# Sequence mixer followed by a top-2 mixture-of-experts block with shared expert

A Trainium2 kernel in raw Bass, and a series of changes to it. Each change is traced through the code, then its result is given.

The kernel runs five stages in turn: weight splitting, a sequence mixer with routing, a plan of expert groups, the routed experts, and `combine`. Each stage gives every engine it uses its own instruction queue and orders the queues only by semaphores, some of which are raised at the start so that the first waits pass. `combine` walks NC = 8 chunks of four 128-row tiles: the tensor engine transposes rows of `n_rows` and computes the shared expert, the scalar engine scales and applies Silu, and the vector engine mixes in the gathered expert rows, normalises and adds `x1`. `n_rows`, `x1`, `ye`, `acc` and `mv` have two halves chosen by chunk parity, while `ve`, `rs` and the transposed operands have one copy. The sync queue loads `n_rows` and `x1` and stores the result; the pool gathers expert rows and computes the inverse roots.

## The inputs

The reference program's inputs, by name, type and shape:

~~~text
L0_attn_x: float32 [4, 1024, 256]
L0_attn_w1: float32 [256, 256]
L0_attn_w2: float32 [256, 256]
L0_attn_w3: float32 [256, 256]
L0_attn_conv_w: float32 [256, 1, 3]
L0_attn_conv_b: float32 [256]
L0_attn_A_w: float32 [512, 256]
L0_attn_A_b: float32 [512]
L0_attn_B_w: float32 [512, 256]
L0_attn_B_b: float32 [512]
L0_attn_C_w: float32 [256, 512]
L0_attn_C_b: float32 [256]
L0_attn_D_w: float32 [256, 256]
L0_attn_D_b: float32 [256]
L0_attn_dl_w: float32 [512, 256]
L0_attn_dl_b: float32 [512]
L0_ffn_ln_gamma: float32 [256]
L0_ffn_ln_beta: float32 [256]
L0_ffn_router_w: float32 [256, 8]
L0_ffn_gate_up_w: float32 [8, 256, 2048]
L0_ffn_down_w: float32 [8, 1024, 256]
L0_ffn_shared_gate_up_w: float32 [256, 512]
L0_ffn_shared_down_w: float32 [256, 256]
~~~

## The kernel

This version passes the check below. Parts that the changes do not touch are left out, as marked.

~~~python
import concourse.bass as bass
from concourse import mybir
from contextlib import ExitStack
F32 = mybir.dt.float32
F32R = mybir.dt.float32r
I32 = mybir.dt.int32
ALU = mybir.AluOpType
ACT = mybir.ActivationFunctionType
AX = mybir.AxisListType
P = 128
B, L, D, H = 4, 1024, 256, 512
E, F, FS, K = 8, 1024, 256, 2
T = B * L
DC, HC, FC, SC = D // P, H // P, F // P, FS // P
HALF = 512
HT = HALF // P
LT = L // P
TT = T // P
EPS = 1e-5
CLIP = 10.0
EXP_CAP = 1e9
W1_AT, DL_AT, A_AT, B_AT = 0, DC * D, DC * (D + H), DC * (D + 2 * H)
C_AT = DC * (D + 3 * H)
DD_AT = C_AT + HC * D
W2_AT, W3_AT = DD_AT + DC * D, DD_AT + 2 * DC * D
RT_AT = W3_AT + DC * D
W_COLS = RT_AT + DC * E
SGU_AT, SDN_AT = 0, DC * 2 * FS
S_COLS = SDN_AT + SC * D
V_CW, V_CB = 0, 3 * DC
V_AB = V_CB + DC
V_BB, V_DLB = V_AB + HC, V_AB + 2 * HC
V_CDB = V_DLB + HC
V_G, V_BE = V_CDB + 2 * DC, V_CDB + 3 * DC
V_COLS = V_BE + DC
def split_weights(nc, weights, consts, w_hi, w_lo, vec, ident, ident_r, zeros, ones, neg_half, eps):
    with ExitStack() as ctx:
        raw = ctx.enter_context(nc.sbuf_tensor("raw_w", [P, W_COLS], F32))
        loaded = [ctx.enter_context(nc.semaphore(f"prep_loaded{i}")) for i in range(len(weights))]
        vec_loaded = ctx.enter_context(nc.semaphore("vec_loaded"))
        hi_ready = ctx.enter_context(nc.semaphore("prep_hi"))
        lo_ready = ctx.enter_context(nc.semaphore("prep_lo"))
        made = ctx.enter_context(nc.semaphore("consts_made"))
# ... lines 44 to 48 left out
        def _(sp):
            for n, (r, hi, lo, at, src, chunks) in enumerate(parts):
                width = src.shape[1]
                sp.dma_start(r[:, at:at + chunks * width].rearrange("p (c n) -> p c n", c=chunks),
                             src.rearrange("(c p) n -> p c n", p=P)).then_inc(loaded[n], 16)
            sp.dma_start(vec[:, :], consts).then_inc(vec_loaded, 16)
            sp.wait_ge(vec_loaded, 16)
        @block.scalar
        def _(act):
            for n, (r, hi, lo, at, src, chunks) in enumerate(parts):
                cols = chunks * src.shape[1]
                act.wait_ge(loaded[n], 16)
                nc.scalar.activation(hi[:, at:at + cols], r[:, at:at + cols], ACT.Copy).then_inc(hi_ready, 1)
            act.wait_ge(made, 3)
            nc.scalar.activation(ident_r[:, :], ident[:, :], ACT.Copy)
        @block.vector
        def _(dve):
            nc.vector.memset(zeros[:, :], 0.0)
            nc.vector.memset(ones[:, :], 1.0)
            nc.vector.memset(neg_half[:, :], -0.5)
            nc.vector.memset(eps[:, :], EPS)
            for n, (r, hi, lo, at, src, chunks) in enumerate(parts):
                cols = chunks * src.shape[1]
                dve.wait_ge(hi_ready, n + 1)
                nc.vector.tensor_tensor(lo[:, at:at + cols], r[:, at:at + cols], hi[:, at:at + cols],
                                        ALU.subtract).then_inc(lo_ready, 1)
            dve.wait_ge(lo_ready, len(parts))
        @block.gpsimd
        def _(pool):
            nc.gpsimd.memset(ident[:, :], 0.0).then_inc(made, 1)
            pool.wait_ge(made, 1)
            nc.gpsimd.affine_select(out=ident[:, :], in_=ident[:, :], compare_op=ALU.not_equal, fill=1.0,
                                    base=0, pattern=[[-1, P]], channel_multiplier=1).then_inc(made, 2)
def mixer(nc, x, xs_dram, x1_dram, n_dram, pick, val, slot_f, fill, w_hi, w_lo, vec, ident, ident_r, zeros, ones, neg_half, eps):
    with ExitStack() as ctx:
        def sb(name, shape, dt=F32):
            return ctx.enter_context(nc.sbuf_tensor(name, shape, dt))
        def sem(name):
            return ctx.enter_context(nc.semaphore(name))
# ... lines 88 to 141 left out
        banks = [ctx.enter_context(nc.psum_tensor(f"bank{i}", [P, HALF], F32)) for i in range(8)]
# ... lines 143 to 168 left out
        LINKS = 20 + 2 * K
        UNITS = [(half, j) for half in range(2) for j in range(HC)]
        NU = len(UNITS)
        HH = ((h_hi, h_lo), (xt_hi[:, :, :].rearrange("p c (a l) -> p (c a) l", l=HALF),
                             xt_lo[:, :, :].rearrange("p c (a l) -> p (c a) l", l=HALF)))
        S_BANKS = ((6, 7), (4, 5))
        U_BANKS = (0, 1, 2, 3)
        BESIDE_A = [([(1, 1)], []), ([], [(0, 9)]), ([], [(0, 10)]), ([], [(0, 11)]),
                    ([], [(1, 2), (1, 3)]), ([], [(1, 4), (1, 5)])]
        BESIDE_C = [[(1, 6)], [(1, 7)], [(1, 8)], [(1, 9)], [(1, 10)], [(1, 11)],
                    [(0, 1), (0, 2)], [(0, 3), (0, 4)], [(0, 5), (0, 6)], [(0, 7), (0, 8)]]
        def run(eng, a_stage, c_step, d_stage):
            def turn(b, first):
                for a in range(6):
                    if not first:
                        for half, d in BESIDE_A[a][0]:
                            d_stage(b * 2 - 2 + half, half, d)
                    a_stage(b, a)
                    if not first:
                        for half, d in BESIDE_A[a][1]:
                            d_stage(b * 2 - 2 + half, half, d)
                for n in range(NU + 2):
                    c_step(b, n)
                    for half, d in BESIDE_C[n]:
                        if half == 0:
                            d_stage(b * 2, 0, d)
                        elif not first:
                            d_stage(b * 2 - 1, 1, d)
# ... lines 197 to 201 left out
        def W(hi_lo, at, c, width, lo=0, n=P):
            return hi_lo[:, at + c * width + lo:at + c * width + lo + n]
        @block.sync
        def _(sp):
            def load_x(b):
                sp.dma_start(x_in[:, :, :], x[b, :, :].rearrange("(t p) d -> p t d", p=P)).then_inc(x_loaded, 16)
            def passed(semaphore, value):
                sp.wait_ge(semaphore, value)
                sp.sem_inc(sp_seen, 1)
            def half_dmas(b, half):
                k = b * 2 + half
                rows = slice(half * HALF, (half + 1) * HALF)
                passed(x1_stored, k * 16 + 16)
                passed(n2_ready, k + 1)
                sp.dma_start(xr[:, :, :], x[b, rows, :].rearrange("(t p) d -> p t d", p=P)).then_inc(xr_loaded, 16)
                passed(x1_ready, k + 1)
                sp.dma_start(x1_dram[b, rows, :].rearrange("(t p) d -> p t d", p=P), xr[:, :, :]).then_inc(x1_stored, 16)
                passed(n2_ready, k + 2)
                sp.dma_start(n_dram[b, rows, :].rearrange("(t p) d -> p t d", p=P), n2[:, :, :]).then_inc(n_stored, 16)
            load_x(0)
            with sp.Fori(1, B) as b:
                passed(t1_done, b * 4)
                load_x(b)
                for half in range(2):
                    half_dmas(b - 1, half)
            for half in range(2):
                half_dmas(B - 1, half)
            sp.wait_ge(x1_stored, 16 + 32 * B)
            sp.wait_ge(n_stored, 16 + 32 * B)
        @block.tensor
        def _(pe):
            def product(out, hi, lo, x_hi, x_lo, first, last):
                nc.tensor.matmul(out, hi, x_hi, start=first, stop=False)
                nc.tensor.matmul(out, hi, x_lo, start=False, stop=False)
                return nc.tensor.matmul(out, lo, x_hi, start=False, stop=last)
# ... lines 237 to 286 left out
            def d_stage(k, half, d):
# ... lines 288 to 347 left out
                if d == 10:
# ... lines 349 to 351 left out
                    nc.tensor.matmul(banks[6][:, 0:E], before[:, :], count[:, :], start=True, stop=True)
                    nc.tensor.matmul(banks[6][:, E:2 * E], ones[:, 0:P], count[:, :], start=True, stop=True).then_inc(counts_done, 1)
            run(pe, a_stage, c_step, d_stage)
        @block.scalar
# ... lines 356 to 434 left out
        def _(dve):
# ... lines 436 to 444 left out
            def a_stage(b, a):
                if a == 0:
                    dve.wait_ge(x_loaded, b * 16 + 16)
                    moments(lambda t: x_in[:, t, :], st, mv, LT, a_order, b * 3 + 1, mv_ready)
                    dve.wait_ge(mv_ready, b + 1)
                    dve.wait_ge(rs_ready, b + 1)
                    for t in range(LT):
                        i = nc.vector.tensor_scalar(x_in[:, t, :], x_in[:, t, :], mv[:, t, 0:1], rs[:, t:t + 1],
# ... lines 453 to 553 left out
                def link(i, n):
                    i.then_inc(route_steps, 1)
                    dve.wait_ge(route_steps, k * LINKS + n + 2)
                def wide(v):
                    return v.unsqueeze(2).to_broadcast([P, HT, E])
# ... lines 559 to 617 left out
        def _(pool):
# ... lines 619 to 625 left out
            def a_stage(b, a):
                if a == 0:
                    pool.wait_ge(mv_ready, b + 1)
                    chain(pool_a, b, [(ve[:, :], mv[:, :, 1], eps[:, 0:LT], ALU.add),
                                      (rs[:, :], ve[:, :], neg_half[:, 0:LT], ALU.pow)]).then_inc(rs_ready, 1)
            def c_step(b, n):
                if n >= 2:
# ... lines 633 to 644 left out
            def d_stage(k, half, d):
                if d == 5:
                    pool.wait_ge(mv2_ready, k + 1)
                    chain(pool_d, k * 7, [(ve2[:, :], mv2[:, 0:HT, 1], eps[:, 0:HT], ALU.add),
                                          (rs2[:, :], ve2[:, :], neg_half[:, 0:HT], ALU.pow)]).then_inc(rs2_ready, 1)
                if d == 6:
                    var = mv2[:, HT:2 * HT, 1]
# ... lines 652 to 659 left out
                if d == 11:
                    pool.wait_ge(slots_ready, k + 2)
                    pool.sem_inc(pool_seen, 1)
                    for t in range(HT):
                        for m in range(K):
                            nc.gpsimd.indirect_dma_start(
                                out=xs_dram, out_offset=bass.IndirectOffsetOnAxis(ap=slot_now[:, t, m:m + 1], axis=0),
                                in_=n2[:, t, :], in_offset=None).then_inc(scattered, 16)
            nc.gpsimd.memset(before[:, :], 1.0).then_inc(before_set, 1)
            pool.wait_ge(before_set, 1)
            nc.gpsimd.affine_select(out=before[:, :], in_=before[:, :], compare_op=ALU.is_gt, fill=0.0,
                                    base=0, pattern=[[1, P]], channel_multiplier=-1).then_inc(before_made, 1)
            pool.sem_inc(h_lo_ready, 2)
            pool.sem_inc(s_done, 2)
            pool.sem_inc(w3_done, 4)
            pool.sem_inc(x1_stored, 16)
            pool.sem_inc(n_stored, 16)
            run(pool, a_stage, c_step, d_stage)
            pool.wait_ge(scattered, 2 * B * 16 * HT * K)
G = 384
GT = G // P
NG = (T * K + E * (G - 1)) // G
CW = 4 * P + D
MAXG = T // G + 1
CAP = T + G
TC = 4
NC = TT // TC
def token_rows(dram):
    return dram.rearrange("b l d -> (b l) d").rearrange("(c t p) d -> c p t d", t=TC, p=P)
def plan(nc, shared, s_hi, s_lo, xs_dram, pick, val, slot_f, fill, slot, weight, group_expert, group_row, zeros):
    with ExitStack() as ctx:
        def sb(name, shape, dt=F32):
            return ctx.enter_context(nc.sbuf_tensor(name, shape, dt))
        def sem(name):
            return ctx.enter_context(nc.semaphore(name))
# ... lines 695 to 713 left out
        steps, ends_ready, ends_cleared = sem("plan_steps"), sem("ends_ready"), sem("ends_cleared")
        loaded = [sem(f"shared_loaded{i}") for i in range(len(shared))]
        s_hi_ready = sem("shared_hi")
        block = ctx.enter_context(nc.Block())
        @block.sync
        def _(sp):
            for n, (at, src, chunks) in enumerate(shared):
                sp.dma_start(raw_s[:, at:at + chunks * src.shape[1]].rearrange("p (c n) -> p c n", c=chunks),
                             src.rearrange("(c p) n -> p c n", p=P)).then_inc(loaded[n], 16)
            sp.wait_ge(ends_ready, 1)
            for e in range(E):
                row = sp.value_load(end_row[0:1, e:e + 1], min_val=e * CAP, max_val=e * CAP + T)
                sp.dma_start(xs_dram[bass.ds(row, G), :].rearrange("(p m) d -> p (m d)", p=P),
                             zeros[:, 0:GT * D]).then_inc(ends_cleared, 16)
            sp.wait_ge(ends_cleared, 16 * E)
        @block.scalar
        def _(act):
            for n, (at, src, chunks) in enumerate(shared):
                cols = slice(at, at + chunks * src.shape[1])
                act.wait_ge(loaded[n], 16)
                nc.scalar.activation(s_hi[:, cols], raw_s[:, cols], ACT.Copy).then_inc(s_hi_ready, 1)
        @block.gpsimd
        def _(pool):
            for n, (at, src, chunks) in enumerate(shared):
                cols = slice(at, at + chunks * src.shape[1])
                pool.wait_ge(s_hi_ready, n + 1)
                nc.gpsimd.tensor_tensor(s_lo[:, cols], raw_s[:, cols], s_hi[:, cols], ALU.subtract)
        @block.vector
        def _(dve):
            n = [0]
            def link(i):
                n[0] += 1
                i.then_inc(steps, 1)
                dve.wait_ge(steps, n[0])
# ... lines 748 to 791 left out
def experts(nc, w_e, xs_dram, y_dram, group_expert, group_row, vec, ident):
    with ExitStack() as ctx:
        def sb(name, shape, dt=F32):
            return ctx.enter_context(nc.sbuf_tensor(name, shape, dt))
        def sem(name):
            return ctx.enter_context(nc.semaphore(name))
        RAW, RING, AHEAD, LAG = 4, FC, 5, 2
# ... lines 799 to 809 left out
        gate_ps = [ctx.enter_context(nc.psum_tensor(f"gate_ps{i}", [P, 512], F32)) for i in range(2)]
        up_ps = [ctx.enter_context(nc.psum_tensor(f"up_ps{i}", [P, 512], F32)) for i in range(2)]
        x_ps = ctx.enter_context(nc.psum_tensor("x_ps", [P, 512], F32))
        down_ps = [ctx.enter_context(nc.psum_tensor(f"down_ps{i}", [P, 512], F32)) for i in range(GT)]
# ... lines 814 to 821 left out
        block = ctx.enter_context(nc.Block())
        def groups(eng, turn):
            turn(0, 0)
            with eng.Fori(0, (NG - 1) // 2) as i:
                for k in range(2):
                    turn(i * 2 + 1 + k, 1 - k)
        assert NG % 2 == 1
        @block.sync
        def _(sp):
            def load_rows(g, par):
                row = sp.value_load(group_row[0:1, bass.ds(g, 1)], min_val=0, max_val=E * CAP - G)
                sp.dma_start(rows[:, par, :, :], xs_dram[bass.ds(row, G), :].rearrange("(t p) d -> p t d", p=P)
                             ).then_inc(rows_loaded[par], 16)
            def load_chunk(g, f, e):
                sp.wait_ge(lo_ready, g * FC + f + 1)
                sp.dma_start(raw[:, f % RAW, :], w_e[e, f, :, :]).then_inc(loaded[f % RAW], 16)
            def store_y(g, par):
                sp.wait_ge(y_ready, g + 2 + 1)
                sp.dma_start(y_dram.rearrange("(g t p) d -> g p t d", t=GT, p=P)[g, :, :, :], y[:, par, :, :]
                             ).then_inc(y_stored[par], 16)
            def expert_of(g):
                return sp.value_load(group_expert[0:1, bass.ds(g, 1)], min_val=0, max_val=E - 1)
            def turn(g, par):
                e = expert_of(g)
                for f in range(FC):
                    load_chunk(g, f, e)
                    if f == 0:
                        if not (isinstance(g, int) and g == 0):
                            sp.wait_ge(x_turned, g * DC)
                        load_rows(g + 1, 1 - par)
            load_rows(0, 0)
            turn(0, 0)
            turn(1, 1)
            turn(2, 0)
            with sp.Fori(0, (NG - 3) // 2) as i:
                for k in range(2):
                    g = i * 2 + 3 + k
                    store_y(g - 3, 0 if k == 0 else 1)
                    turn(g, 1 - k)
            e = expert_of(NG)
            for f in range(AHEAD):
                load_chunk(NG, f, e)
            for g in range(NG - 3, NG):
                store_y(g, g % 2)
            sp.wait_ge(y_stored[0], 16 + 16 * ((NG + 1) // 2))
            sp.wait_ge(y_stored[1], 16 + 16 * (NG // 2))
        @block.tensor
        def _(pe):
            def turn_rows(g, par, c):
                if c == 0:
                    pe.wait_ge(rows_loaded[par], (g_half(g, par)) * 16 + 16)
                pe.wait_ge(x_f_ready, g * DC + c + 1)
                for t in range(GT):
                    i = nc.tensor.transpose(x_ps[:, t * P:(t + 1) * P], rows[:, par, t, c * P:(c + 1) * P], ident[:, :])
                i.then_inc(x_turned, 1)
            def gate_up(g, par, f):
                pe.wait_ge(lo_ready, g * FC + f + 1 + RAW)
                if f == 0:
                    pe.wait_ge(x_lo_ready, g * DC + DC)
                pe.wait_ge(h_ready, g * FC + f + 1)
                for ps, at, done in ((gate_ps, 0, gate_done), (up_ps, 2 * P, up_done)):
                    out = ps[f % 2][:, 0:G]
                    for c in range(DC):
                        cols = slice(at + c * P, at + (c + 1) * P)
                        nc.tensor.matmul(out, e_hi[:, f, cols], xg_hi[:, par, c, :], start=c == 0, stop=False)
                        nc.tensor.matmul(out, e_hi[:, f, cols], xg_lo[:, par, c, :], start=False, stop=False)
                        i = nc.tensor.matmul(out, e_lo[:, f, cols], xg_hi[:, par, c, :], start=False, stop=c == DC - 1)
                    i.then_inc(done, 1)
            def down(g, f):
                pe.wait_ge(h_lo_ready, g * FC + f + 1)
                if f == 0:
                    pe.wait_ge(y_ready, g + 2)
                for t in range(GT):
                    toks = slice(t * P, (t + 1) * P)
                    out = down_ps[t][:, 0:D]
                    nc.tensor.matmul(out, hg_hi[:, f % 4, toks], e_hi[:, f, 4 * P:CW], start=f == 0, stop=False)
                    nc.tensor.matmul(out, hg_hi[:, f % 4, toks], e_lo[:, f, 4 * P:CW], start=False, stop=False)
                    i = nc.tensor.matmul(out, hg_lo[:, f % 4, toks], e_hi[:, f, 4 * P:CW], start=False, stop=f == FC - 1)
                i.then_inc(down_done, 1)
            def turn(g, par):
                for f in range(FC):
                    gate_up(g, par, f)
                    if f >= LAG:
                        down(g, f - LAG)
                    elif not (isinstance(g, int) and g == 0):
                        down(g - 1, FC + f - LAG)
                    if f in (2, 4):
                        turn_rows(g + 1, 1 - par, (f - 2) // 2)
            for c in range(DC):
                turn_rows(0, 0, c)
            groups(pe, turn)
            for f in range(FC - LAG, FC):
                down(NG - 1, f)
        @block.scalar
        def _(act):
            def split(g, f):
                act.wait_ge(loaded[f % RAW], (g * (FC // RAW) + f // RAW) * 16 + 16)
                act.wait_ge(down_done, g * FC + f + 1)
                nc.scalar.activation(e_hi[:, f, :], raw[:, f % RAW, :], ACT.Copy).then_inc(hi_ready, 1)
            def rows_hi(g, par, c):
                act.wait_ge(x_turned, g * DC + c + 1)
                nc.scalar.activation(xg_hi[:, par, c, :], x_ps[:, 0:G], ACT.Identity,
                                     bias=vec[:, V_BE + c:V_BE + c + 1],
                                     scale=vec[:, V_G + c:V_G + c + 1]).then_inc(x_hi_ready, 1)
            def turn(g, par):
                for f in range(FC):
                    act.wait_ge(clipped, g * FC + f + 1)
                    nc.scalar.activation(gate[:, f % 2, :], gate[:, f % 2, :], ACT.Silu).then_inc(silu_ready, 1)
                    ahead = f + AHEAD
                    split(g + ahead // FC, ahead % FC)
                    if f in (3, 5):
                        rows_hi(g + 1, 1 - par, (f - 3) // 2)
                    act.wait_ge(h_ready, g * FC + f + 1 + 2)
                    nc.scalar.activation(hg_hi[:, f % 4, :], gate[:, f % 2, :], ACT.Copy).then_inc(h_hi_ready, 1)
            act.sem_inc(down_done, FC)
            for c in range(DC):
                rows_hi(0, 0, c)
            for f in range(AHEAD):
                split(0, f)
            groups(act, turn)
        @block.vector
        def _(dve):
            def rows_lo(g, par, c):
                dve.wait_ge(x_hi_ready, g * DC + c + 1)
                nc.vector.tensor_scalar(xg_f[:, c, :], x_ps[:, 0:G], vec[:, V_G + c:V_G + c + 1],
                                        vec[:, V_BE + c:V_BE + c + 1], ALU.mult, ALU.add).then_inc(x_f_ready, 1)
                dve.wait_ge(x_f_ready, g * DC + c + 2)
                nc.vector.tensor_tensor(xg_lo[:, par, c, :], xg_f[:, c, :], xg_hi[:, par, c, :],
                                        ALU.subtract).then_inc(x_lo_ready, 1)
            def copy_y(g, par):
                dve.wait_ge(down_done, (g + 1) * FC + FC)
                dve.wait_ge(y_stored[par], (g_half(g, par)) * 16 + 16)
                for t in range(GT):
                    i = nc.vector.tensor_copy(y[:, par, t, :], down_ps[t][:, 0:D])
                i.then_inc(y_ready, 1)
            def turn(g, par):
                for f in range(FC):
                    if f == LAG and not (isinstance(g, int) and g == 0):
                        copy_y(g - 1, 1 - par)
                    dve.wait_ge(gate_done, g * FC + f + 1)
                    nc.vector.tensor_scalar(gate[:, f % 2, :], gate_ps[f % 2][:, 0:G], CLIP, -CLIP,
                                            ALU.min, ALU.max).then_inc(clipped, 1)
                    dve.wait_ge(silu_ready, g * FC + f + 1)
                    dve.wait_ge(up_done, g * FC + f + 1)
                    nc.vector.tensor_tensor(gate[:, f % 2, :], up_ps[f % 2][:, 0:G], gate[:, f % 2, :],
                                            ALU.mult).then_inc(h_ready, 1)
                    if f in (3, 5):
                        rows_lo(g + 1, 1 - par, (f - 3) // 2)
                    dve.wait_ge(h_hi_ready, g * FC + f + 1)
                    nc.vector.tensor_tensor(hg_lo[:, f % 4, :], gate[:, f % 2, :], hg_hi[:, f % 4, :],
                                            ALU.subtract).then_inc(h_lo_ready, 1)
            dve.sem_inc(x_f_ready, 1)
            dve.sem_inc(h_ready, 2)
            dve.sem_inc(y_ready, 2)
            for par in range(2):
                dve.sem_inc(y_stored[par], 16)
            for c in range(DC):
                rows_lo(0, 0, c)
            groups(dve, turn)
            copy_y(NG - 1, 0)
        @block.gpsimd
        def _(pool):
            def split(g, f):
                pool.wait_ge(hi_ready, g * FC + f + 1)
                nc.gpsimd.tensor_tensor(e_lo[:, f, :], raw[:, f % RAW, :], e_hi[:, f, :], ALU.subtract).then_inc(lo_ready, 1)
            pool.sem_inc(lo_ready, RAW)
            for f in range(AHEAD):
                split(0, f)
            def turn(g, par):
                for f in range(FC):
                    ahead = f + AHEAD
                    split(g + ahead // FC, ahead % FC)
            groups(pool, turn)
def g_half(g, par):
    if isinstance(g, int):
        return g // 2
    return (g - par) // 2
def combine(nc, y_dram, n_dram, x1_dram, out, slot, weight, s_hi, s_lo, vec, ident, neg_half, eps):
    with ExitStack() as ctx:
        def sb(name, shape, dt=F32):
            return ctx.enter_context(nc.sbuf_tensor(name, shape, dt))
        def sem(name):
            return ctx.enter_context(nc.semaphore(name))
        x1 = sb("c_x1", [P, 2, TC, D])
        n_rows = sb("c_n", [P, 2, TC, D])
        ye = sb("c_ye", [P, 2, TC, K, D])
        acc = sb("c_acc", [P, 2, TC, D])
        nt_hi = sb("nt_hi", [P, DC, HALF], F32R)
        nt_lo = sb("nt_lo", [P, DC, HALF], F32R)
        nt_f = sb("nt_f", [P, DC, HALF])
        gate = sb("c_gate", [P, SC, HALF])
        hid_hi = sb("hid_hi", [P, SC, HALF], F32R)
        hid_lo = sb("hid_lo", [P, SC, HALF], F32R)
        st = sb("c_st", [P, TC, 6])
        mv = sb("c_mv", [P, 2, TC, 2])
        ve = sb("c_ve", [P, TC])
        rs = sb("c_rs", [P, TC])
        nt_ps, gate_ps, up_ps, down_ps = ([ctx.enter_context(nc.psum_tensor(f"{name}{i}", [P, HALF], F32)) for i in range(2)]
                                          for name in ("nt_ps", "c_gate_ps", "c_up_ps", "c_down_ps"))
        x1_loaded = [sem(f"c_x1_loaded{i}") for i in range(2)]
        n_loaded = [sem(f"c_n_loaded{i}") for i in range(2)]
        gathered = [sem(f"gathered{i}") for i in range(2)]
        stored = [sem(f"out_stored{i}") for i in range(2)]
        nt_done, nt_hi_ready, nt_f_ready, nt_lo_ready = sem("nt_done"), sem("nt_hi_ready"), sem("nt_f_ready"), sem("nt_lo_ready")
        gate_done, up_done, down_done = sem("c_gate_done"), sem("c_up_done"), sem("c_down_done")
        clipped, silu_ready, hid_ready = sem("c_clipped"), sem("c_silu"), sem("c_hid_ready")
        hid_hi_ready, hid_lo_ready = sem("c_hid_hi"), sem("c_hid_lo")
        mixed, mixed_one, order, seen = sem("c_mixed"), sem("c_mixed_one"), sem("c_order"), sem("c_seen")
        moments_ready, rs_ready, ve_ready = sem("c_moments"), sem("c_rs_ready"), sem("c_ve_ready")
        normed, out_ready = sem("c_normed"), sem("c_out_ready")
        block = ctx.enter_context(nc.Block())
        def steps(eng, turn):
            turn(0, 0, True)
            with eng.Fori(0, (NC - 2) // 2) as i:
                for k in range(2):
                    turn(i * 2 + 1 + k, 1 - k, True)
            turn(NC - 1, 1, False)
        assert NC % 2 == 0
        @block.sync
        def _(sp):
            def load_n(c, par):
                sp.dma_start(n_rows[:, par, :, :], token_rows(n_dram)[c, :, :, :]).then_inc(n_loaded[par], 16)
            def load_x1(c, par):
                sp.dma_start(x1[:, par, :, :], token_rows(x1_dram)[c, :, :, :]).then_inc(x1_loaded[par], 16)
            def store(c, par):
                sp.wait_ge(out_ready, c + 3)
                sp.dma_start(token_rows(out)[c, :, :, :], x1[:, par, :, :]).then_inc(stored[par], 16)
            for par in range(2):
                load_n(par, par)
                load_x1(par, par)
            with sp.Fori(0, (NC - 2) // 2) as i:
                for par in range(2):
                    c = i * 2 + par
                    sp.wait_ge(nt_done, c * DC + DC)
                    load_n(c + 2, par)
                    store(c, par)
                    sp.wait_ge(stored[par], i * 16 + 16)
                    load_x1(c + 2, par)
            for par in range(2):
                store(NC - 2 + par, par)
            for par in range(2):
                sp.wait_ge(stored[par], 16 * (NC // 2))
        @block.gpsimd
        def _(pool):
            def roots(c):
                pool.wait_ge(moments_ready, c + 1)
                if c >= 1:
                    pool.wait_ge(normed, c)
                nc.gpsimd.tensor_tensor(ve[:, :], mv[:, c % 2, :, 1], eps[:, 0:TC], ALU.add).then_inc(ve_ready, 1)
                pool.wait_ge(ve_ready, c + 1)
                nc.gpsimd.tensor_tensor(rs[:, :], ve[:, :], neg_half[:, 0:TC], ALU.pow).then_inc(rs_ready, 1)
            for c in range(NC):
                if c >= 2:
                    pool.wait_ge(mixed, c - 1)
                for t in range(TC):
                    for k in range(K):
                        nc.gpsimd.indirect_dma_start(
                            out=ye[:, c % 2, t, k, :], out_offset=None, in_=y_dram,
                            in_offset=bass.IndirectOffsetOnAxis(ap=slot[:, c * TC + t, k:k + 1], axis=0)
                        ).then_inc(gathered[c % 2], 16)
                if c >= 1:
                    roots(c - 1)
            roots(NC - 1)
        @block.tensor
        def _(pe):
            def turned(c, par):
                pe.wait_ge(n_loaded[par], g_half(c, par) * 16 + 16)
                pe.wait_ge(nt_hi_ready, c * DC + DC)
                pe.wait_ge(nt_f_ready, c * DC + DC)
                for f in range(DC):
                    for t in range(TC):
                        i = nc.tensor.transpose(nt_ps[f][:, t * P:(t + 1) * P], n_rows[:, par, t, f * P:(f + 1) * P],
                                                ident[:, :])
                    i.then_inc(nt_done, 1)
            def gate_up(c):
                pe.wait_ge(nt_lo_ready, c + 1)
                pe.wait_ge(hid_ready, c * SC + SC)
                for f in range(SC):
                    for ps, at, done in ((gate_ps, 0, gate_done), (up_ps, FS, up_done)):
                        for m in range(DC):
                            cols = slice(SGU_AT + m * 2 * FS + at + f * P, SGU_AT + m * 2 * FS + at + (f + 1) * P)
                            nc.tensor.matmul(ps[f][:, :], s_hi[:, cols], nt_hi[:, m, :], start=m == 0, stop=False)
                            nc.tensor.matmul(ps[f][:, :], s_hi[:, cols], nt_lo[:, m, :], start=False, stop=False)
                            i = nc.tensor.matmul(ps[f][:, :], s_lo[:, cols], nt_hi[:, m, :], start=False, stop=m == DC - 1)
                        i.then_inc(done, 1)
            def down(c):
                pe.wait_ge(mixed_one, c + 1)
                pe.wait_ge(hid_lo_ready, c + 1)
                for t in range(TC):
                    toks = slice(t * P, (t + 1) * P)
                    out_ps = down_ps[t // 2][:, (t % 2) * D:(t % 2 + 1) * D]
                    for f in range(SC):
                        cols = slice(SDN_AT + f * D, SDN_AT + (f + 1) * D)
                        nc.tensor.matmul(out_ps, hid_hi[:, f, toks], s_hi[:, cols], start=f == 0, stop=False)
                        nc.tensor.matmul(out_ps, hid_hi[:, f, toks], s_lo[:, cols], start=False, stop=False)
                        i = nc.tensor.matmul(out_ps, hid_lo[:, f, toks], s_hi[:, cols], start=False, stop=f == SC - 1)
                i.then_inc(down_done, 1)
            def turn(c, par, beside):
                if beside:
                    turned(c + 1, 1 - par)
                    gate_up(c + 1)
                    down(c + 1)
            turned(0, 0)
            gate_up(0)
            down(0)
            steps(pe, turn)
        @block.scalar
        def _(act):
            def shared(c):
                for f in range(DC):
                    act.wait_ge(nt_done, c * DC + f + 1)
                    if f == 0:
                        act.wait_ge(up_done, c * SC + SC)
                    b, g = vec[:, V_BE + f:V_BE + f + 1], vec[:, V_G + f:V_G + f + 1]
                    nc.scalar.activation(nt_hi[:, f, :], nt_ps[f][:, :], ACT.Identity, bias=b, scale=g).then_inc(nt_hi_ready, 1)
                    nc.scalar.activation(nt_f[:, f, :], nt_ps[f][:, :], ACT.Identity, bias=b, scale=g).then_inc(nt_f_ready, 1)
                for f in range(SC):
                    act.wait_ge(clipped, c * SC + f + 1)
                    nc.scalar.activation(gate[:, f, :], gate[:, f, :], ACT.Silu).then_inc(silu_ready, 1)
                act.wait_ge(down_done, c + 1)
                act.wait_ge(hid_ready, c * SC + SC + SC)
                nc.scalar.activation(hid_hi[:, :, :], gate[:, :, :], ACT.Copy).then_inc(hid_hi_ready, 1)
            def turn(c, par, beside):
                if beside:
                    shared(c + 1)
            act.sem_inc(nt_hi_ready, DC)
            act.sem_inc(nt_f_ready, DC)
            shared(0)
            steps(act, turn)
        @block.vector
        def _(dve):
            def nt_low(c):
                dve.wait_ge(nt_f_ready, c * DC + 2 * DC)
                nc.vector.tensor_tensor(nt_lo[:, :, :], nt_f[:, :, :], nt_hi[:, :, :], ALU.subtract).then_inc(nt_lo_ready, 1)
            def clip(c, f):
                dve.wait_ge(gate_done, c * SC + f + 1)
                nc.vector.tensor_scalar(gate[:, f, :], gate_ps[f][:, :], CLIP, -CLIP, ALU.min, ALU.max).then_inc(clipped, 1)
            def times_up(c, f):
                dve.wait_ge(silu_ready, c * SC + f + 1)
                dve.wait_ge(up_done, c * SC + f + 1 + SC)
                nc.vector.tensor_tensor(gate[:, f, :], up_ps[f][:, :], gate[:, f, :], ALU.mult).then_inc(hid_ready, 1)
            def hid_low(c):
                dve.wait_ge(hid_hi_ready, c + 1)
                nc.vector.tensor_tensor(hid_lo[:, :, :], gate[:, :, :], hid_hi[:, :, :], ALU.subtract).then_inc(hid_lo_ready, 1)
            def mix(c, par, m):
                if m == 0:
                    dve.wait_ge(out_ready, c + 1)
                    dve.wait_ge(down_done, c + 2)
                    dve.wait_ge(gathered[par], g_half(c, par) * 16 * TC * K + 16 * TC * K)
                for t in range(TC):
                    before = down_ps[t // 2][:, (t % 2) * D:(t % 2 + 1) * D] if m == 0 else acc[:, par, t, :]
                    j = nc.vector.scalar_tensor_tensor(out=acc[:, par, t, :], in0=ye[:, par, t, m, :],
                                                       scalar=weight[:, bass.ds(c * TC + t, 1), m:m + 1].rearrange("p t k -> p (t k)"),
                                                       in1=before, op0=ALU.mult, op1=ALU.add)
                j.then_inc(mixed_one if m == 0 else mixed, 1)
            def stats(c, par):
                dve.wait_ge(mixed, c + 1)
                for t in range(TC):
                    j = nc.vector.bn_stats(st[:, t, :], acc[:, par, t, :])
                j.then_inc(order, 1)
                dve.wait_ge(order, c + 1)
                dve.sem_inc(seen, 1)
                for t in range(TC):
                    j = nc.vector.bn_aggr(mv[:, par, t, :], st[:, t, :])
                j.then_inc(moments_ready, 1)
            def norm(c, par):
                dve.wait_ge(rs_ready, c + 1)
                for t in range(TC):
                    j = nc.vector.tensor_scalar(acc[:, par, t, :], acc[:, par, t, :], mv[:, par, t, 0:1], rs[:, t:t + 1],
                                                ALU.subtract, ALU.mult)
                j.then_inc(normed, 1)
            def finish(c, par):
                dve.wait_ge(normed, c + 1)
                dve.wait_ge(x1_loaded[par], g_half(c, par) * 16 + 16)
                nc.vector.tensor_tensor(x1[:, par, :, :], x1[:, par, :, :], acc[:, par, :, :], ALU.add).then_inc(out_ready, 1)
            def turn(c, par, beside):
                first = isinstance(c, int) and c == 0
                if beside:
                    nt_low(c + 1)
                mix(c, par, 0)
                if beside:
                    clip(c + 1, 0)
                    clip(c + 1, 1)
                dve.wait_ge(mixed_one, c + 2)
                mix(c, par, 1)
                if beside:
                    times_up(c + 1, 0)
                    times_up(c + 1, 1)
                stats(c, par)
                if beside:
                    hid_low(c + 1)
                if not first:
                    norm(c - 1, 1 - par)
                    finish(c - 1, 1 - par)
            dve.sem_inc(mixed_one, 1)
            dve.sem_inc(out_ready, 2)
            dve.sem_inc(hid_ready, SC)
            dve.sem_inc(up_done, SC)
            dve.sem_inc(down_done, 1)
            nt_low(0)
            clip(0, 0)
            clip(0, 1)
            times_up(0, 0)
            times_up(0, 1)
            hid_low(0)
            steps(dve, turn)
            norm(NC - 1, 1)
            finish(NC - 1, 1)
def program(nc, d, out):
    scratch = lambda name, shape: nc.dram_tensor(name, shape, F32, kind="Internal").ap()
    x1_dram = scratch("x1_scratch", (B, L, D))
    n_dram = scratch("n_scratch", (B, L, D))
    xs_dram = scratch("xs_scratch", (E * CAP, D))
    y_dram = scratch("y_scratch", (NG * G, D))
    with ExitStack() as ctx:
        def sb(name, shape, dt=F32):
            return ctx.enter_context(nc.sbuf_tensor(name, shape, dt))
        vec = sb("vec", [P, V_COLS])
# ... lines 1240 to 1244 left out
        ident = sb("ident", [P, P])
        neg_half = sb("neg_half", [P, LT])
        eps = sb("eps", [P, LT])
        with ExitStack() as first:
            def sb1(name, shape, dt=F32):
                return first.enter_context(nc.sbuf_tensor(name, shape, dt))
# ... lines 1251 to 1256 left out
            split_weights(nc, [(W1_AT, d["w1_t"], DC), (DL_AT, d["dl_w_t"], DC), (A_AT, d["A_w_t"], DC),
                               (B_AT, d["B_w_t"], DC), (C_AT, d["C_w_t"], HC), (DD_AT, d["D_w_t"], DC),
                               (W2_AT, d["w2_t"], DC), (W3_AT, d["w3_t"], DC), (RT_AT, d["router"], DC)],
                          d["vecs"], w_hi, w_lo, vec, ident, ident_r, zeros, ones, neg_half, eps)
            mixer(nc, d["x"], xs_dram, x1_dram, n_dram, pick, val, slot_f, fill, w_hi, w_lo, vec, ident, ident_r,
                  zeros, ones, neg_half, eps)
            plan(nc, [(SGU_AT, d["sgu"], DC), (SDN_AT, d["sdn"], SC)], s_hi, s_lo, xs_dram, pick, val, slot_f, fill,
                 slot, weight, group_expert, group_row, zeros)
        experts(nc, d["w_e"], xs_dram, y_dram, group_expert, group_row, vec, ident)
        combine(nc, y_dram, n_dram, x1_dram, out, slot, weight, s_hi, s_lo, vec, ident, neg_half, eps)
def kernel(**inputs):
    import numpy as np
    import concourse.bacc as bacc
    from concourse.bass_utils import run_bass_kernel_spmd as run
    a = {k.replace("L0_attn_", "").replace("L0_ffn_", "f_"): np.asarray(v) for k, v in inputs.items()}
    cols = lambda v: v.reshape(-1, P).T
# ... lines 1273 to 1280 left out
    arrays = {k: np.ascontiguousarray(v) for k, v in arrays.items()}
    nc = bacc.Bacc("TRN2", target_bir_lowering=False, num_devices=1)
    d = {k: nc.dram_tensor(k, v.shape, mybir.dt.from_np(v.dtype), kind="ExternalInput").ap() for k, v in arrays.items()}
    out = nc.dram_tensor("out", (B, L, D), F32, kind="ExternalOutput").ap()
# ... lines 1285 to 1287 left out
~~~

## The check

Each version is built for the chip and then run in the instruction-level simulator with its race detector on. The run must end, and the outputs must be finite and agree with the reference within bounds. A version can fail by a data race (a PSUM bank conflict among them), a semaphore race, a deadlock, NaN or inf, wrong values, a read of memory that it has not written, or a refusal by the build. The simulator fills memory that was never written with NaN and refuses most reads of bytes that still belong to an earlier tile.

## Change 1, to the kernel above

~~~diff
--- before.py
+++ after.py
@@ -1065,10 +1065,10 @@
         def _(pool):
             def roots(c):
                 pool.wait_ge(moments_ready, c + 1)
+                nc.gpsimd.tensor_tensor(ve[:, :], mv[:, c % 2, :, 1], eps[:, 0:TC], ALU.add).then_inc(ve_ready, 1)
+                pool.wait_ge(ve_ready, c + 1)
                 if c >= 1:
                     pool.wait_ge(normed, c)
-                nc.gpsimd.tensor_tensor(ve[:, :], mv[:, c % 2, :, 1], eps[:, 0:TC], ALU.add).then_inc(ve_ready, 1)
-                pool.wait_ge(ve_ready, c + 1)
                 nc.gpsimd.tensor_tensor(rs[:, :], ve[:, :], neg_half[:, 0:TC], ALU.pow).then_inc(rs_ready, 1)
             for c in range(NC):
                 if c >= 2:
@@ -1214,7 +1214,6 @@
                     norm(c - 1, 1 - par)
                     finish(c - 1, 1 - par)
             dve.sem_inc(mixed_one, 1)
-            dve.sem_inc(out_ready, 2)
             dve.sem_inc(hid_ready, SC)
             dve.sem_inc(up_done, SC)
             dve.sem_inc(down_done, 1)
~~~

In `roots` this moves the `normed` wait from ahead of the write of `ve` to just ahead of the write of `rs`, and it removes the vector engine's starting `sem_inc` of 2 on `out_ready`. Two things are to be checked: whether `ve` is rewritten only after the previous chunk's `pow` has read it, and whether `out_ready` can still reach every count that `mix` and `store` wait for.

`roots(c)` now writes `ve` after only `pool.wait_ge(moments_ready, c + 1)`. The last reader of `ve` is the `pow` of `roots(c - 1)`, and only `norm(c - 1)` waits for its `rs_ready`. On the vector engine `norm(c - 1)` comes after `stats(c)`, which raises `moments_ready`, so from c = 1 no wait puts the write behind that read. The race detector may ask for one. The chip would not be harmed: by the Trainium skill's page "GPSIMD Engine Reference", each core finishes its share of one instruction before it starts the next.

`out_ready` now starts at 0, and only `finish` adds to it, one per chunk. In the vector engine's turn 0, `mix(0, 0, 0)` waits for 1. The first increment is that of `finish(0, 0)`, called in turn 1 behind that wait, so the engine waits for itself. `stats(0, 0)` is behind it too, so the pool stops in `roots(0)` and never reaches the write of `ve` at c = 1. Eight finishes could not meet the 10 of chunk 7's `store` either.

Verdict: it deadlocks.

Result: the version deadlocked.

~~~text
DeadlockException: Deadlock detected!
simulate(): machine quiescent with 9 timeline(s) still parked — deadlock:
  Core 0: DVE waits for an instruction of its own.
  The program has branches, so an instruction said to be still to come may never run.
  Core 0: DVE is stuck at I-5910 (EventSemaphore, just before kernel.py:1173): c_out_ready (Sem243) is 0 and must be >= 1. DVE I-6078 (TensorTensor, kernel.py:1196) would add 1, but comes 70 instructions after this wait, on the same engine; 3 more instructions would add to it.
  Core 0: PE is stuck at I-5615 (EventSemaphore, just before kernel.py:1115): c_mixed_one (Sem236) is 1 and must be >= 2. DVE I-5914 (TensorScalarPtr, kernel.py:1173) would add 1, but comes 4 instructions after I-5910, where DVE is stuck; 3 more instructions would add to it.
[cut]
~~~

## Change 2, to the kernel above

~~~diff
--- before.py
+++ after.py
@@ -1031,11 +1031,13 @@
         normed, out_ready = sem("c_normed"), sem("c_out_ready")
         block = ctx.enter_context(nc.Block())
         def steps(eng, turn):
-            turn(0, 0, True)
-            with eng.Fori(0, (NC - 2) // 2) as i:
-                for k in range(2):
-                    turn(i * 2 + 1 + k, 1 - k, True)
-            turn(NC - 1, 1, False)
+            for c in range(2):
+                turn(c, c, 2)
+            with eng.Fori(1, NC // 2 - 1) as i:
+                for par in range(2):
+                    turn(i * 2 + par, par, 2)
+            for par in range(2):
+                turn(NC - 2 + par, par, 1 - par)
         assert NC % 2 == 0
         @block.sync
         def _(sp):
@@ -1049,14 +1051,21 @@
             for par in range(2):
                 load_n(par, par)
                 load_x1(par, par)
-            with sp.Fori(0, (NC - 2) // 2) as i:
+            def n_next(c, par):
+                sp.wait_ge(nt_done, c * DC + DC)
+                load_n(c + 2, par)
+            def x1_next(c, par):
+                store(c, par)
+                sp.wait_ge(stored[par], g_half(c, par) * 16 + 16)
+                load_x1(c + 2, par)
+            n_next(0, 0)
+            with sp.Fori(0, (NC - 4) // 2) as i:
                 for par in range(2):
-                    c = i * 2 + par
-                    sp.wait_ge(nt_done, c * DC + DC)
-                    load_n(c + 2, par)
-                    store(c, par)
-                    sp.wait_ge(stored[par], i * 16 + 16)
-                    load_x1(c + 2, par)
+                    n_next(i * 2 + par + 1, 1 - par)
+                    x1_next(i * 2 + par, par)
+            n_next(NC - 3, 1)
+            for par in range(2):
+                x1_next(NC - 4 + par, par)
             for par in range(2):
                 store(NC - 2 + par, par)
             for par in range(2):
~~~

This regroups the turns of `steps` into even-odd pairs with a numeric third argument, and reorders the sync queue so that each `load_n` is issued ahead of the preceding chunk's `store` and `load_x1`. Two things are to be checked: whether the peeled and looped calls cover every chunk once with its right parity, and whether each `nt_done` wait in `n_next` can be met before the `store` queued behind it.

NC is 8, so the peeled calls are `turn(0, 0, 2)` and `turn(1, 1, 2)`, the loop over i = 1, 2 gives chunks 2 to 5, and the tail gives `turn(6, 0, 1)` and `turn(7, 1, 0)`. Each parity is c mod 2. The bodies test the third argument only as `if beside:`, true for chunks 0 to 6 and false for 7. On the sync queue `n_next` takes chunks 0, 1 to 4, then 5, loading 2 to 7; `x1_next` takes 0 to 5, and the last two stores are 6 and 7. Every chunk occurs once with its parity.

The queue runs `n_next(c + 1)`, then `x1_next(c)`. The first waits for the transposes that open the tensor engine's turn c. They need `load_n(c + 1)`, issued by `n_next(c - 1)`, and `down(c)` ahead of them needs `mix` and `hid_low(c)` of the vector engine's turn c - 1. `finish(c)` comes only in turn c + 1, so nothing there waits for `store(c)`. That finish needs chunk c + 2 of `n_rows`, loaded by the earlier `n_next(c)`, and brings `out_ready` to 2 + c + 1.

Verdict: it passes the check.

Result: the version passed the check.

## Change 3, to the kernel above

~~~diff
--- before.py
+++ after.py
@@ -1044,7 +1044,7 @@
             def load_x1(c, par):
                 sp.dma_start(x1[:, par, :, :], token_rows(x1_dram)[c, :, :, :]).then_inc(x1_loaded[par], 16)
             def store(c, par):
-                sp.wait_ge(out_ready, c + 3)
+                sp.wait_ge(out_ready, c + 1)
                 sp.dma_start(token_rows(out)[c, :, :, :], x1[:, par, :, :]).then_inc(stored[par], 16)
             for par in range(2):
                 load_n(par, par)
~~~

This lowers the count of `out_ready` that `store` waits for from `c + 3` to `c + 1`, leaving the semaphore's other waits and increments as they were. Two things are to be checked: whether `out_ready` at `c + 1` implies that `finish(c)` has written its half of `x1`, and whether `load_x1(c + 2)` refills that half only after `finish(c)` is done with it.

`dve.sem_inc(out_ready, 2)` starts the count at 2 and `finish` adds one per chunk in order, so `finish(c)` brings it to c + 3. A count of c + 1 stands for the finishes through chunk c - 2 only. `store(0, 0)` waits for 1, which the starting 2 meets before any finish. Ahead of it in `combine` the sync queue has waited only for `nt_done` at 2, which follows `n_loaded[0]`; `x1_loaded` is waited for in `finish` alone. So the store's read of half 0 of `x1` is ordered neither after `finish(0, 0)` nor after the write by `load_x1(0, 0)`. Being on the same queue does not help: the Trainium skill's page "DMA: Bandwidth & Descriptors" requires a wait on the first DMA's semaphore.

`load_x1(2, 0)` waits for `stored[0]` at 16, which the early store supplies. `finish(0, 0)` runs in the vector engine's turn 1, so the refill can land in half 0 before it. This second fault is met later, because that load is queued behind the completion of the store that already races.

Verdict: it fails with a data race.

Result: the version failed with a data race.

~~~text
RaceCondition: Single-core race (core 0)
READ(c_x1) without proper synchronization with prior op WRITE(c_x1) that updates c_x1_loaded0 to 16, but this READ only waited on c_x1_loaded0 >= 0. Both are SDMA packets (numbered per (queue, engine) ring, over the whole run, in the order their producers registered them): prior is packets on HWDGE queue of SP (qSPDynamicHW) engines 0,1,2,3,4,5,6,7,8,9,10,11,12,13,14,15 (#345 on engine 0); current is packets on HWDGE queue of SP (qSPDynamicHW) engines 0,1,2,3,4,5,6,7,8,9,10,11,12,13,14,15 (#349 on engine 0): same ring (engine 0), but no packet from #345 up to (not including) #349 carries DMB,  [cut]
[cut]
~~~

## Change 4, on top of change 2

~~~diff
--- before.py
+++ after.py
@@ -1014,8 +1014,8 @@
         hid_lo = sb("hid_lo", [P, SC, HALF], F32R)
         st = sb("c_st", [P, TC, 6])
         mv = sb("c_mv", [P, 2, TC, 2])
-        ve = sb("c_ve", [P, TC])
-        rs = sb("c_rs", [P, TC])
+        ve = sb("c_ve", [P, 2, TC])
+        rs = sb("c_rs", [P, 2, TC])
         nt_ps, gate_ps, up_ps, down_ps = ([ctx.enter_context(nc.psum_tensor(f"{name}{i}", [P, HALF], F32)) for i in range(2)]
                                           for name in ("nt_ps", "c_gate_ps", "c_up_ps", "c_down_ps"))
         x1_loaded = [sem(f"c_x1_loaded{i}") for i in range(2)]
@@ -1074,11 +1074,11 @@
         def _(pool):
             def roots(c):
                 pool.wait_ge(moments_ready, c + 1)
-                if c >= 1:
-                    pool.wait_ge(normed, c)
-                nc.gpsimd.tensor_tensor(ve[:, :], mv[:, c % 2, :, 1], eps[:, 0:TC], ALU.add).then_inc(ve_ready, 1)
+                if c >= 2:
+                    pool.wait_ge(normed, c - 1)
+                nc.gpsimd.tensor_tensor(ve[:, c % 2, :], mv[:, c % 2, :, 1], eps[:, 0:TC], ALU.add).then_inc(ve_ready, 1)
                 pool.wait_ge(ve_ready, c + 1)
-                nc.gpsimd.tensor_tensor(rs[:, :], ve[:, :], neg_half[:, 0:TC], ALU.pow).then_inc(rs_ready, 1)
+                nc.gpsimd.tensor_tensor(rs[:, c % 2, :], ve[:, c % 2, :], neg_half[:, 0:TC], ALU.pow).then_inc(rs_ready, 1)
             for c in range(NC):
                 if c >= 2:
                     pool.wait_ge(mixed, c - 1)
@@ -1125,18 +1125,21 @@
                         nc.tensor.matmul(out_ps, hid_hi[:, f, toks], s_lo[:, cols], start=False, stop=False)
                         i = nc.tensor.matmul(out_ps, hid_lo[:, f, toks], s_hi[:, cols], start=False, stop=f == SC - 1)
                 i.then_inc(down_done, 1)
-            def turn(c, par, beside):
-                if beside:
-                    turned(c + 1, 1 - par)
+            def turn(c, par, later):
+                if later >= 1:
                     gate_up(c + 1)
+                if later >= 2:
+                    turned(c + 2, par)
+                if later >= 1:
                     down(c + 1)
             turned(0, 0)
             gate_up(0)
+            turned(1, 1)
             down(0)
             steps(pe, turn)
         @block.scalar
         def _(act):
-            def shared(c):
+            def turned(c):
                 for f in range(DC):
                     act.wait_ge(nt_done, c * DC + f + 1)
                     if f == 0:
@@ -1144,18 +1147,23 @@
                     b, g = vec[:, V_BE + f:V_BE + f + 1], vec[:, V_G + f:V_G + f + 1]
                     nc.scalar.activation(nt_hi[:, f, :], nt_ps[f][:, :], ACT.Identity, bias=b, scale=g).then_inc(nt_hi_ready, 1)
                     nc.scalar.activation(nt_f[:, f, :], nt_ps[f][:, :], ACT.Identity, bias=b, scale=g).then_inc(nt_f_ready, 1)
+            def hidden(c):
                 for f in range(SC):
                     act.wait_ge(clipped, c * SC + f + 1)
                     nc.scalar.activation(gate[:, f, :], gate[:, f, :], ACT.Silu).then_inc(silu_ready, 1)
                 act.wait_ge(down_done, c + 1)
                 act.wait_ge(hid_ready, c * SC + SC + SC)
                 nc.scalar.activation(hid_hi[:, :, :], gate[:, :, :], ACT.Copy).then_inc(hid_hi_ready, 1)
-            def turn(c, par, beside):
-                if beside:
-                    shared(c + 1)
+            def turn(c, par, later):
+                if later >= 1:
+                    hidden(c + 1)
+                if later >= 2:
+                    turned(c + 2)
             act.sem_inc(nt_hi_ready, DC)
             act.sem_inc(nt_f_ready, DC)
-            shared(0)
+            turned(0)
+            hidden(0)
+            turned(1)
             steps(act, turn)
         @block.vector
         def _(dve):
@@ -1196,29 +1204,29 @@
             def norm(c, par):
                 dve.wait_ge(rs_ready, c + 1)
                 for t in range(TC):
-                    j = nc.vector.tensor_scalar(acc[:, par, t, :], acc[:, par, t, :], mv[:, par, t, 0:1], rs[:, t:t + 1],
+                    j = nc.vector.tensor_scalar(acc[:, par, t, :], acc[:, par, t, :], mv[:, par, t, 0:1], rs[:, par, t:t + 1],
                                                 ALU.subtract, ALU.mult)
                 j.then_inc(normed, 1)
             def finish(c, par):
                 dve.wait_ge(normed, c + 1)
                 dve.wait_ge(x1_loaded[par], g_half(c, par) * 16 + 16)
                 nc.vector.tensor_tensor(x1[:, par, :, :], x1[:, par, :, :], acc[:, par, :, :], ALU.add).then_inc(out_ready, 1)
-            def turn(c, par, beside):
+            def turn(c, par, later):
                 first = isinstance(c, int) and c == 0
-                if beside:
-                    nt_low(c + 1)
                 mix(c, par, 0)
-                if beside:
+                if later >= 1:
                     clip(c + 1, 0)
                     clip(c + 1, 1)
                 dve.wait_ge(mixed_one, c + 2)
                 mix(c, par, 1)
-                if beside:
+                if later >= 1:
                     times_up(c + 1, 0)
                     times_up(c + 1, 1)
                 stats(c, par)
-                if beside:
+                if later >= 1:
                     hid_low(c + 1)
+                if later >= 2:
+                    nt_low(c + 2)
                 if not first:
                     norm(c - 1, 1 - par)
                     finish(c - 1, 1 - par)
@@ -1233,6 +1241,7 @@
             times_up(0, 0)
             times_up(0, 1)
             hid_low(0)
+            nt_low(1)
             steps(dve, turn)
             norm(NC - 1, 1)
             finish(NC - 1, 1)
~~~

This doubles `ve` and `rs` by parity and moves the transposes, their scaling and `nt_low` a chunk further ahead, splitting the scalar engine's `shared` into `turned` and `hidden`. Two things are to be checked: whether `nt_hi`, `nt_f` and `nt_lo` are refilled only after the previous chunk's readers finish, and whether every wait in the new order, `n_loaded` included, is met by work not queued behind it.

The scalar engine's `turned(c)` waits for `up_done` at 2c + 2: the starting 2 plus two for each chunk through c - 1. Matmuls complete in program order, as the Trainium skill's page "TensorE: Matmul & The Clock Gate" states, so `gate_up(c - 1)` has read `nt_hi` and `nt_lo`. It had waited for `nt_lo_ready` at c, so `nt_low(c - 1)` has read `nt_f`. `nt_low(c)` follows these scalings through `nt_f_ready` at 2c + 4. All three refills are ordered. For `ve` and `rs`, `normed` at c - 1 puts `norm(c - 2)`, and the `pow` before it, ahead of reusing that half.

In vector turn c, `mix(c, par, 0)` needs `down(c)`, queued behind `turned(c + 1, 1 - par)`, and `nt_low(c + 2)` needs `turned(c + 2, par)`, queued ahead of `down(c + 1)`. The rows of `turned(c + 2, par)` come from `n_next(c)`, behind `x1_next(c - 2)`, whose store needs `finish` of turn c - 1. `store(c - 1)` needs the finish after `nt_low(c + 2)`, but `n_next(c)` is ahead of it. `gate_up(c + 1)` needs `nt_low(c + 1)` and `times_up(c, f)` of turn c - 1. Every wait is met by earlier work.

Verdict: it passes the check.

Result: the version passed the check.
